# Context cross layer, self-attention and routed expert layer over two batches

A Trainium2 kernel in raw Bass, and a series of changes to it. Each change is traced through the code, then its result is given.

The kernel programs each engine by hand inside one `nc.Block()`, and counting semaphores carry every dependency between engines. Matmul operands are split into a high and a low float32r part: the scalar engine (for `ctxN_hi` the vector engine) writes the high part, and the vector engine or the GPSIMD engine subtracts it from the source to get the low part. A cross stage runs over context chunks, then for each batch an attention pipeline of `PIPE` steps scores 32 units, with softmax, turning, head output and the next projections staggered by fixed lags. Eight PSUM banks are shared by name between the stages, so one bank serves as score, projection, norm-turn and output space in turn. The experts follow in order, with the gate, up and down weights streamed through small slots that the sync engine reloads when the low-part semaphores allow it.

## The inputs

The reference program's inputs, by name, type and shape:

~~~text
x: float32 [2, 512, 512]
ctx_1024: float32 [2, 8192, 512]
L0_attn_Wq: float32 [512, 512]
L0_attn_Wkv: float32 [512, 128]
L0_attn_Wo: float32 [512, 512]
L0_attn_norm_w: float32 [512]
L0_attn_norm_b: float32 [512]
L0_attn_out_norm_w: float32 [512]
L0_attn_out_norm_b: float32 [512]
L0_ffn_router_w: float32 [8, 512]
L0_ffn_w_gate: float32 [8, 1024, 512]
L0_ffn_w_up: float32 [8, 1024, 512]
L0_ffn_w_down: float32 [8, 512, 1024]
~~~

## The kernel

This version passes the check below. Parts that the changes do not touch are left out, as marked.

~~~python
from contextlib import ExitStack
import concourse.bass as bass
from concourse import mybir
F32 = mybir.dt.float32
F32R = mybir.dt.float32r
ALU = mybir.AluOpType
ACT = mybir.ActivationFunctionType
AX_X = mybir.AxisListType.X
P = 128
EPS = 1e-5
JITTER = 2.0 * 0.01
LOWEST = -3.0e38
def build(nc, x, ctxN_in, ctxT_in, Wq, Wkv, Wo, norm_w, norm_b, out_norm_w, out_norm_b, routerT, gate_upT, downT, out):
    B, S, D = x.shape
    L = ctxN_in.shape[1]
    E, NF = gate_upT.shape[:2]
    DH = Wkv.shape[1] // 2
    HEADS = Wq.shape[1] // DH
    SCALE = float(DH) ** -0.5
    KD = D // P
    NT = B * S // P
    TB = NT // B
    NC = L // P
    T = B * S
    PAIRS = HEADS // 2
    UNITS = HEADS * TB
    assert B == 2 and D == 512 and S == 512 and DH == 64 and KD == TB and NC % 4 == 0 and NF == 8
    SLOTS = 5
    HEAD_STEPS = 8
    x_dram = x.rearrange("b (t p) d -> p (b t) d", p=P)
    out_dram = out.rearrange("b (t p) d -> p (b t) d", p=P)
    ctxN_pairs = ctxN_in.rearrange("b (j u p) d -> (b j) p u d", u=2, p=P)
    with ExitStack() as top:
        def sem(name):
            return top.enter_context(nc.semaphore(name))
        def sb(scope, name, shape, dt=F32):
            return scope.enter_context(nc.sbuf_tensor(name, shape, dt))
        def split_sb(scope, name, shape):
            return sb(scope, name + "_hi", shape, F32R), sb(scope, name + "_lo", shape, F32R)
        bank = [top.enter_context(nc.psum_tensor(f"bank{i}", [P, 512], F32)) for i in range(8)]
        TURN = bank[0:2]
        X1, ACC = bank[2:4], bank[4:8]
        SIM, HEAD_OUT = bank[2:4] + bank[6:7], bank[4:6]
        K_BANK, V_BANK = (bank[0], bank[7]), (bank[1], bank[6])
        Q_BANK = ((bank[2], bank[4], bank[5], bank[7]), (bank[7], bank[4], bank[5], bank[7]))
        NORM_BANKS = bank[7:8]
        Y_OF = (bank[2:4] + bank[0:2], bank[0:2] + bank[6:8])
        GATE, UP, DOWN_OUT = bank[2:4], bank[4:6], bank[6:8]
        x_res = sb(top, "x_res", [P, NT, D])
        xT_hi, xT_lo = split_sb(top, "xT", [P, KD, T])
        xn = sb(top, "xn", [P, TB, D])
        ident = sb(top, "ident", [P, P])
        rank = sb(top, "rank", [P, E])
        neg_half = sb(top, "neg_half", [P, TB])
        rw_raw = sb(top, "rw_raw", [P, KD, E])
        rw = sb(top, "rw", [P, KD, 2, E], F32R)
        NORMS = ("a", "b", "b2", "c", "y")
        stats = {n: sb(top, f"stats_{n}", [P, NT, 6]) for n in NORMS}
# ... lines 59 to 158 left out
        def f32(ap):
            return ap.bitcast(F32)
        def quarters(b):
            return b[:, :].rearrange("p (c q) -> p c q", c=4)
        def tile_cols(t):
            return slice(t * P, (t + 1) * P)
        USES = 1 + PAIRS
        LOS = 2 + 2 * PAIRS
        def split_to(p):
            return 2 + 2 * (p + 1)
        TURN_LAG, SPLIT_LAG = 5, 4
        OUT_LAG = SPLIT_LAG + TB + 2
        PIPE = UNITS + OUT_LAG
        def pair_out(u):
            w = u - OUT_LAG + 1
            return w // (2 * TB) if w >= 0 and w % (2 * TB) == 2 * TB - 1 else None
        ADD_AT, B_STAT_AT, B_FIRST_AT, B2_STAT_AT, B2_SHIFT_AT, B_BIAS_AT = 0, 3, 9, 10, 17, 21
        Y_STAT_AT, Y_SHIFT_AT, Y_ADD_AT, C_STAT_AT, C_NORM_AT = 3, 10, 15, 16, 26
        X_BIAS_AT = 22
        TURN_AT = (26, 30)
        Q_AT = {1: 2, 2: 7, 3: 15}
        KV_AT = 36
        def tile_at(u, first, every):
            t = (u - first) // every
            return t if u >= first and (u - first) % every == 0 and t < TB else None
        ADD_ORDER = (2, 0, 1, 3)
        def q_at(u):
            return [p for p in Q_AT if Q_AT[p] == u]
        def group(n, g):
            if n == "a":
                return (range(0, TB // 2), range(TB // 2, TB), range(TB, NT))[g]
            return range(TB * g, TB * g + TB)
        def hidden_order(e_first):
            return [(c, s) for s in range(2) for c in range(NF)] if e_first else [(c, s) for c in range(NF) for s in range(2)]
        NORM_TURN, LOGITS_AT, ROUTE_AT = NF - 1, NF, NF + 1
        CTX_TURN = ({5: (TB, TB + 1), 6: (TB + 2, TB + 3)}, {6: (0, 1), 7: (2, 3)})
        def landed_at(g):
            return 16 * (g // 4 + 1)
        block = top.enter_context(nc.Block())
        @block.sync
        def _(sp):
            def load_ctx(j, s):
                sp.dma_start(ctxT_raw[:, s], ctxT_in[bass.ds(j, 1)].rearrange("a p c f -> p (a c) f")).then_inc(ctxT_loaded[s], 16)
                sp.dma_start(ctxN_raw[:, s], ctxN_pairs[bass.ds(j, 1)].rearrange("a p u d -> p (a u) d")).then_inc(ctxN_loaded[s], 16)
# ... lines 203 to 220 left out
            def load_gate_up(q, m, slot, first=False):
                if not first:
                    sp.wait_ge(guT_lo_done, m - 1)
                sp.dma_start(gu_raw[:, slot], gate_upT_chunks[bass.ds(q, 1)].rearrange("a p m j f -> p (a m) j f")).then_inc(gu_loaded[slot], 16)
            def load_down(e, k, first=False):
                if not first:
                    sp.wait_ge(dnT_lo_done, NF * e + 2 * k - 2)
                sp.dma_start(down_raw[:, 2 * (k % 2):2 * (k % 2) + 2, :],
                             downT_pairs[bass.ds(NF // 2 * e + k, 1)].rearrange("a p c d -> p (a c) d")).then_inc(down_loaded[k % 2], 16)
            sp.wait_ge(proj_done, USES * B)
            for m in range(NF):
# ... lines 232 to 248 left out
        def _(pool):
# ... lines 250 to 256 left out
            def power(n, g):
                pool.wait_ge(norm_var[n], g + 1)
                tiles = slice(group(n, g).start, group(n, g).stop)
                nc.gpsimd.tensor_tensor(rstd[n][:, tiles], var_eps[n][:, tiles], neg_half[:, 0:len(group(n, g))],
                                        ALU.pow).then_inc(norm_rstd[n], 1)
            def ctx_lo(g, k):
                pool.wait_ge(ctxN_hi_done, g + 1)
                nc.gpsimd.tensor_tensor(ctxN_lo[:, k % 2, :], ctxN_raw[:, (k // 2) % 2, k % 2, :],
                                        f32(ctxN_hi[:, k % 2, :]), ALU.subtract).then_inc(ctxN_lo_done, 1)
            def weight_lo(k):
# ... lines 267 to 270 left out
                if k == 2 * KD - 1:
                    pool.wait_ge(w_hi_done, 2 * KD + 1)
                    nc.gpsimd.tensor_tensor(wkv_lo[:], wkv_raw[:], f32(wkv_hi[:]), ALU.subtract).then_inc(w_lo_done, 1)
            power("a", 0)
# ... lines 275 to 289 left out
            def x_bias(t):
                pool.wait_ge(b_plain, t + 1)
                nc.gpsimd.tensor_tensor(x_res[:, t, :], x_res[:, t, :], ob_row[:], ALU.add).then_inc(x_biased, 1)
# ... lines 293 to 303 left out
            def b_weight(t):
                pool.wait_ge(b_scaled, TB + t + 1)
                nc.gpsimd.tensor_tensor(xn[:, t, :], xn[:, t, :], nw_row[:], ALU.mult).then_inc(b_weighted, 1)
            def y_weight(t):
                pool.wait_ge(y_scaled, t + 1)
                nc.gpsimd.tensor_tensor(y_sb[:, t, :], y_sb[:, t, :], ow_row[:], ALU.mult).then_inc(y_weighted, 1)
# ... lines 310 to 328 left out
        def _(act):
            def xT_hi_tile(n, t, banks):
                act.wait_ge(xn_turned[n], t + 1)
                nc.scalar.activation(xT_hi[:, :, tile_cols(t)], quarters(banks[t % len(banks)]), ACT.Copy).then_inc(xT_hi_done[n], 1)
            for t in range(TB):
                xT_hi_tile("a", t, bank)
            def ctxT_hi_step(g, k, landed, first=False):
                act.wait_ge(ctxT_loaded[(k // 2) % 2], landed)
                if not first:
                    act.wait_ge(x1_done, g - 1)
                nc.scalar.activation(ctxT_hi[:, k % 2], ctxT_raw[:, (k // 2) % 2, :, tile_cols(k % 2)],
                                     ACT.Copy).then_inc(ctxT_hi_done, 1)
            def gelu_step(g, k, first=False):
                act.wait_ge(x1_done, g + 1)
                if not first:
                    act.wait_ge(hid_done, g - 1)
                nc.scalar.activation(activated[:, k % 2, :], X1[k % 2][:, :], ACT.Gelu_apprx_tanh).then_inc(gelu_done, 1)
            def hid_hi_step(g, k, first=False):
                act.wait_ge(hid_done, g + 1)
                if not first:
                    act.wait_ge(cross_done, g - 1)
                nc.scalar.activation(hidT_hi[:, k % 2, :], hid[:, k % 2, :], ACT.Copy).then_inc(hidT_hi_done, 1)
            def weight_hi(k):
                if k == 0:
                    act.wait_ge(w_loaded, 48)
                raw, hi = ((w_raw, wq_hi), (wo_raw, wo_hi))[k // KD]
                c = k % KD
                nc.scalar.activation(hi[:, c, :], raw[:, c, :], ACT.Copy).then_inc(w_hi_done, 1)
                if k == 2 * KD - 1:
                    nc.scalar.activation(wkv_hi[:], wkv_raw[:], ACT.Copy).then_inc(w_hi_done, 1)
            def cross_step(g, k, landed, ahead2=True, ahead1=True, first=False):
                if ahead2:
                    ctxT_hi_step(g + 2, k + 2, landed)
                if ahead1:
                    gelu_step(g + 1, k + 1, first)
                    hid_hi_step(g + 1, k + 1, first)
# ... lines 365 to 368 left out
            for b in range(B):
                g0 = b * NC
                for k in range(HEAD_STEPS):
                    for t in CTX_TURN[b].get(k, ()):
                        xT_hi_tile("ab"[b], t, TURN)
                    cross_step(g0 + k, k, landed_at(g0 + k + 2), first=(b == 0 and k == 0))
                    if b == 1:
                        weight_hi(k)
                with act.Fori(HEAD_STEPS // 4, NC // 4 - 1) as i:
                    for k in range(4):
                        cross_step(4 * i + (g0 + k), k, 16 * i + landed_at(g0 + k + 2))
                for k in range(NC - 4, NC):
                    last = b == B - 1
                    cross_step(g0 + k, k, landed_at(g0 + k + 2), ahead2=not last or k < NC - 2, ahead1=not last or k < NC - 1)
            def guT_hi_step(m, slot, landed, free=None):
                act.wait_ge(gu_loaded[slot], landed)
                if free is not None:
                    act.wait_ge(up_done, free)
                nc.scalar.activation(guT_hi[:, slot], gu_raw[:, slot], ACT.Copy).then_inc(guT_hi_done, 1)
            def k_hi(b):
                act.wait_ge(proj_done, USES * b + 1)
                ps = K_BANK[b]
                nc.scalar.activation(vT[DH:P, :], ps[DH:P, :], ACT.Copy).then_inc(vT_done, 1)
                for half in (slice(0, DH), slice(DH, P)):
                    nc.scalar.activation(kT_hi[half, :], ps[0:DH, :], ACT.Copy).then_inc(proj_hi_done, 1)
            def v_hi(b):
                act.wait_ge(v_turned, b + 1)
                if b == 1:
                    act.wait_ge(pv_done, HEADS)
                nc.scalar.activation(vp_hi[:, :, 1, :], V_BANK[b][:, 0:TB * DH].rearrange("p (t d) -> p t d", t=TB),
                                     ACT.Copy).then_inc(v_hi_done, 1)
            def q_hi(b, p):
                act.wait_ge(proj_done, USES * b + 2 + p)
                if b == 1:
                    if p < PAIRS - 1:
                        act.wait_ge(y_begun, 1)
                    else:
                        act.wait_ge(y_done, TB)
                for r, half in enumerate((slice(0, DH), slice(DH, P))):
                    nc.scalar.activation(q_o[half, p, r, :], Q_BANK[b][p][half, :], ACT.Copy,
                                         scale=SCALE).then_inc(proj_hi_done, 1)
            def y_copy(b):
                for t in range(TB):
                    act.wait_ge(y_done, TB * b + t + 1)
                    if b == 1:
                        act.wait_ge(self_added, t + 1)
                    nc.scalar.activation(y_sb[:, t, :], Y_OF[b][t][:, :], ACT.Copy).then_inc(y_copied, 1)
            def normalised(n, i, tile, done):
                act.wait_ge(norm_shift[n], 1)
                nc.scalar.activation(tile, tile, ACT.Identity, bias=shift[n][:, i:i + 1],
                                     scale=rstd[n][:, i:i + 1]).then_inc(done, 1)
# ... lines 420 to 422 left out
            for b in range(B):
# ... lines 424 to 426 left out
                for u in range(PIPE):
                    v = UNITS * b + u
                    if 0 <= u - SPLIT_LAG < UNITS:
# ... lines 430 to 433 left out
                        nc.scalar.activation(probT_hi[:, h % 2, :, tile_cols(i)], quarters(TURN[w % 2]),
                                             ACT.Copy).then_inc(probT_hi_done, 1)
                    if u < UNITS:
                        act.wait_ge(max_done, v + 1)
                        if v >= SLOTS:
                            act.wait_ge(prob_turned, v - SLOTS + 1)
                        nc.scalar.activation(prob[:, v % SLOTS, :], SIM[u % 3][:, :], ACT.Exp,
                                             bias=neg_max[:, v:v + 1], accum_out=row_sum[:, v:v + 1]).then_inc(exp_done, 1)
                    t = tile_at(u, (B2_SHIFT_AT, Y_SHIFT_AT)[b] + 1, 1)
                    if t is not None and b == 0:
                        normalised("b2", TB + t, xn[:, t, :], b_scaled)
                    elif t is not None:
                        normalised("y", t, y_sb[:, t, :], y_scaled)
                    for p in q_at(u):
                        q_hi(b, p)
                    t = tile_at(u, TURN_AT[b], 2)
                    if t is not None:
                        xT_hi_tile("bc"[b], (TB, 0)[b] + t, NORM_BANKS)
                    p = pair_out(u)
                    if p is not None:
                        act.wait_ge(pv_done, HEADS * b + 2 * p + 2)
                        nc.scalar.activation(q_o[:, p, 0, :], HEAD_OUT[p % 2][:, :], ACT.Copy).then_inc(oT_hi_done, 1)
                    if b == 0 and u == KV_AT:
                        k_hi(1)
                    if b == 0 and u == PIPE - 1:
                        v_hi(1)
                    if b == 1 and u == UNITS:
                        nc.scalar.activation(rw[:, :, 0, :], rw_raw[:], ACT.Copy).then_inc(rw_hi_done, 1)
                        for m in range(2):
                            guT_hi_step(m, m, 16)
            def dnT_hi_step(e, c, landed, first):
                act.wait_ge(down_loaded[(c // 2) % 2], landed)
                if not first:
                    act.wait_ge(down_done, NT * e)
                nc.scalar.activation(dnT_hi[:, c, :], down_raw[:, c % 4, :], ACT.Copy).then_inc(dnT_hi_done, 1)
            def silu_step(n, v, first):
                act.wait_ge(gate_done, v + 1)
                if not first:
                    act.wait_ge(act_done, v - 1)
                nc.scalar.activation(activated[:, n % 2, :], GATE[n % 2][:, :], ACT.Silu).then_inc(silu_done, 1)
            def hT_hi_step(c, s, n, v):
                act.wait_ge(act_done, v + 1)
                nc.scalar.activation(hT_hi[:, c, s * S:(s + 1) * S], hid[:, n % 2, :], ACT.Copy).then_inc(hT_hi_done, 1)
            def expert(e, first, last):
                for n, (c, s) in enumerate(hidden_order(first)):
                    v = 2 * NF * e + n
                    k = n - NF if first else n // 2
                    if first and n == NORM_TURN:
                        for t in range(TB, NT):
                            xT_hi_tile("c", t, Y_OF[1])
                    if first:
                        guT_hi_step(n + 2, n % 2, 16 * (n // 2 + 2), n + 1)
                    if k >= 0 and (first or n % 2 == 0):
                        dnT_hi_step(e, k, 32 * e + 16 * (k // 4 + 1), first)
                    silu_step(n, v, first and n < 2)
                    hT_hi_step(c, s, n, v)
                    if not first and n % 2 == 1 and not (last and k + 2 >= NF):
                        guT_hi_step(NF * e + NF + k + 2, k % 2, 64 * e + 16 * (NF // 2 + k // 2 + 2), v + 1)
                    if first and n == ROUTE_AT + 3:
                        act.wait_ge(route_gap, 1)
                        nc.scalar.activation(r_exp[:], r_gap[:], ACT.Exp, scale=-1.0).then_inc(route_exp, 1)
            y_copy(1)
            expert(0, True, False)
            with act.Fori(1, E - 1) as e:
                expert(e, False, False)
            expert(E - 1, False, True)
        @block.vector
        def _(dve):
            V = nc.vector
            def stat_tile(n, src, t):
                V.bn_stats(stats[n][:, t, :], src).then_inc(norm_stat[n], 1)
# ... lines 505 to 512 left out
            def shift_tiles(n, g):
                dve.wait_ge(norm_rstd[n], g + 1)
                tiles = slice(group(n, g).start, group(n, g).stop)
                V.scalar_tensor_tensor(shift[n][:, tiles], mv[n][:, tiles, 0], -1.0, rstd[n][:, tiles],
                                       ALU.mult, ALU.mult).then_inc(norm_shift[n], 1)
            def norm_tile(n, t, done):
                V.tensor_scalar(xn[:, t % TB, :], x_res[:, t, :], mv[n][:, t, 0:1], rstd[n][:, t:t + 1],
                                ALU.subtract, ALU.mult).then_inc(done, 1)
            def xT_lo_tile(n, t, banks):
                dve.wait_ge(xT_hi_done[n], t + 1)
                V.tensor_tensor(xT_lo[:, :, tile_cols(t)], quarters(banks[t % len(banks)]), f32(xT_hi[:, :, tile_cols(t)]),
                                ALU.subtract).then_inc(xT_lo_done[n], 1)
            def b_first(b, t):
                norm_tile("b", TB * b + t, b_plain)
            def b_second_stat(b, t):
                dve.wait_ge(b_plain, TB * b + t + 1)
                stat_tile("b2", xn[:, t, :], TB * b + t)
            def b_scale(t):
                V.scalar_tensor_tensor(xn[:, t, :], xn[:, t, :], mv["b2"][:, t, 0:1], nw_row[:],
                                       ALU.subtract, ALU.mult).then_inc(b_scaled, 1)
            def b_last(t):
                dve.wait_ge(b_scaled, t + 1)
                V.scalar_tensor_tensor(xn[:, t, :], xn[:, t, :], rstd["b2"][:, t:t + 1], nb_row[:],
                                       ALU.mult, ALU.add).then_inc(xn_ready["b"], 1)
# ... lines 537 to 547 left out
            def ctxT_lo_step(g, k):
                dve.wait_ge(ctxT_hi_done, g + 1)
                V.tensor_tensor(ctxT_lo[:, k % 2], ctxT_raw[:, (k // 2) % 2, :, tile_cols(k % 2)], f32(ctxT_hi[:, k % 2]),
                                ALU.subtract).then_inc(ctxT_lo_done, 1)
            def ctxN_hi_step(g, k, landed, first=False):
                dve.wait_ge(ctxN_loaded[(k // 2) % 2], landed)
                if not first:
                    dve.wait_ge(cross_done, g - 1)
                V.tensor_copy(ctxN_hi[:, k % 2, :], ctxN_raw[:, (k // 2) % 2, k % 2, :]).then_inc(ctxN_hi_done, 1)
            def hid_step(g, k, first=False):
                dve.wait_ge(gelu_done, g + 1)
                if not first:
                    dve.wait_ge(hidT_lo_done, g - 1)
                V.tensor_tensor(hid[:, k % 2, :], X1[k % 2][:, :], activated[:, k % 2, :], ALU.mult).then_inc(hid_done, 1)
            def hid_lo_step(g, k):
                dve.wait_ge(hidT_hi_done, g + 1)
                V.tensor_tensor(hidT_lo[:, k % 2, :], hid[:, k % 2, :], f32(hidT_hi[:, k % 2, :]),
                                ALU.subtract).then_inc(hidT_lo_done, 1)
# ... lines 566 to 601 left out
            def cross_step(g, k, landed, ahead2=True, ahead1=True, first=False):
                if ahead2:
                    ctxT_lo_step(g + 2, k + 2)
                if ahead1:
                    ctxN_hi_step(g + 1, k + 1, landed, first)
                    hid_step(g + 1, k + 1, first)
                    hid_lo_step(g + 1, k + 1)
# ... lines 609 to 613 left out
            for b in range(B):
# ... lines 615 to 628 left out
                for k in range(NC - 4, NC):
                    last = b == B - 1
                    cross_step(g0 + k, k, landed_at(g0 + k + 1), ahead2=not last or k < NC - 2, ahead1=not last or k < NC - 1)
            def guT_lo_step(m, slot):
                dve.wait_ge(guT_hi_done, m + 1)
                V.tensor_tensor(guT_lo[:, slot], gu_raw[:, slot], f32(guT_hi[:, slot]), ALU.subtract).then_inc(guT_lo_done, 1)
            def k_lo(b):
                dve.wait_ge(proj_hi_done, LOS * b + 2)
                for half in (slice(0, DH), slice(DH, P)):
                    V.tensor_tensor(kT_lo[half, :], K_BANK[b][0:DH, :], f32(kT_hi[0:DH, :]), ALU.subtract).then_inc(proj_lo_done, 1)
            def v_lo(b):
                dve.wait_ge(v_hi_done, b + 1)
                V.tensor_tensor(vp_lo[:, :, 1, :], V_BANK[b][:, 0:TB * DH].rearrange("p (t d) -> p t d", t=TB),
                                f32(vp_hi[:, :, 1, :]), ALU.subtract).then_inc(v_lo_done, 1)
            def q_lo(b, p):
                dve.wait_ge(proj_hi_done, LOS * b + split_to(p))
                for r, (own, other) in enumerate(((slice(0, DH), slice(DH, P)), (slice(DH, P), slice(0, DH)))):
                    V.scalar_tensor_tensor(q_o[other, p, r, :], Q_BANK[b][p][own, :], SCALE, f32(q_o[own, p, r, :]),
                                           ALU.mult, ALU.subtract).then_inc(proj_lo_done, 1)
            k_lo(0)
            q_lo(0, 0)
            v_lo(0)
            def b_behind(u):
                t = tile_at(u, ADD_AT, 1)
                if t is not None:
                    if t == 0:
                        dve.wait_ge(cross_done, B * NC)
# ... lines 656 to 677 left out
                if t is not None:
                    dve.wait_ge(b_weighted, t + 1)
                    V.tensor_tensor(xn[:, t, :], xn[:, t, :], nb_row[:], ALU.add).then_inc(xn_ready["b"], 1)
            def c_behind(u):
                t = tile_at(u, Y_STAT_AT, 1)
                if t is not None:
# ... lines 684 to 706 left out
            for b in range(B):
                if b == 1:
                    q_lo(1, 0)
                for u in range(PIPE):
                    v = UNITS * b + u
                    if u < UNITS:
                        dve.wait_ge(sim_done, v + 1)
                        V.tensor_reduce(neg_max[:, v:v + 1], SIM[u % 3][:, :], AX_X, ALU.max, negate=True).then_inc(max_done, 1)
                    if 0 <= u - 1 < UNITS:
                        dve.wait_ge(exp_done, v)
                        V.reciprocal(row_inv[:, v - 1:v], row_sum[:, v - 1:v]).then_inc(inv_done, 1)
                    if 0 <= u - SPLIT_LAG < UNITS:
                        w, i, h = v - SPLIT_LAG, (u - SPLIT_LAG) % TB, (u - SPLIT_LAG) // TB
                        dve.wait_ge(probT_hi_done, w + 1)
                        V.tensor_tensor(probT_lo[:, h % 2, :, tile_cols(i)], quarters(TURN[w % 2]),
                                        f32(probT_hi[:, h % 2, :, tile_cols(i)]), ALU.subtract).then_inc(probT_lo_done, 1)
                    (b_behind, c_behind)[b](u)
                    for p in q_at(u):
                        q_lo(b, p)
                    t = tile_at(u, TURN_AT[b] + 1, 2)
                    if t is not None:
                        xT_lo_tile("bc"[b], (TB, 0)[b] + t, NORM_BANKS)
                    p = pair_out(u - 1)
                    if p is not None:
                        dve.wait_ge(oT_hi_done, PAIRS * b + p + 1)
                        V.tensor_tensor(q_o[:, p, 1, :], HEAD_OUT[p % 2][:, :], f32(q_o[:, p, 0, :]),
                                        ALU.subtract).then_inc(oT_lo_done, 1)
                    if b == 0 and u == KV_AT:
                        k_lo(1)
                    if b == 1 and u == UNITS:
                        dve.wait_ge(rw_hi_done, 1)
                        V.tensor_tensor(rw[:, :, 1, :], rw_raw[:], f32(rw[:, :, 0, :]), ALU.subtract).then_inc(rw_lo_done, 1)
                        for m in range(2):
                            guT_lo_step(m, m)
                if b == 0:
                    v_lo(1)
            def over_experts(ap):
                return ap.unsqueeze(2).broadcast_to([P, NT, E])
            def route_parts():
                step = [0]
                def then(ins):
                    step[0] += 1
                    ins.then_inc(route_step, 1)
                    dve.wait_ge(route_step, step[0])
# ... lines 751 to 785 left out
            def hidden_step(c, s, n, v, first):
                dve.wait_ge(silu_done, v + 1)
                dve.wait_ge(up_done, v + 1)
                if not first:
                    dve.wait_ge(hT_lo_done, v - 1)
                V.tensor_tensor(hid[:, n % 2, :], UP[n % 2][:, :], activated[:, n % 2, :], ALU.mult).then_inc(act_done, 1)
                dve.wait_ge(hT_hi_done, v + 1)
                V.tensor_tensor(hT_lo[:, c, s * S:(s + 1) * S], hid[:, n % 2, :],
                                f32(hT_hi[:, c, s * S:(s + 1) * S]), ALU.subtract).then_inc(hT_lo_done, 1)
            def last_norm_part(n):
                tiles = range(TB, NT)
# ... lines 797 to 819 left out
                    dve.wait_ge(xn_turned["c"], TB)
                    for t in tiles:
                        norm_tile("c", t, xn_ready["c"])
            def expert(e, first, last):
                for n, (c, s) in enumerate(hidden_order(first)):
                    v = 2 * NF * e + n
                    k = n - NF if first else n // 2
                    if first and n == NORM_TURN:
                        for t in range(TB, NT):
                            xT_lo_tile("c", t, Y_OF[1])
                    if first and n == LOGITS_AT:
                        for half in range(2):
                            dve.wait_ge(logits_done, half + 1)
                            V.tensor_copy(logitT[:, half * S:(half + 1) * S], TURN[half][0:2 * E, :]).then_inc(logits_copied, 1)
                    if first:
                        guT_lo_step(n + 2, n % 2)
                    if k >= 0 and (first or n % 2 == 0):
                        dve.wait_ge(dnT_hi_done, NF * e + k + 1)
                        V.tensor_tensor(dnT_lo[:, k, :], down_raw[:, k % 4, :], f32(dnT_hi[:, k, :]),
                                        ALU.subtract).then_inc(dnT_lo_done, 1)
                    hidden_step(c, s, n, v, first and n < 2)
                    if first:
                        last_norm_part(n)
                        if ROUTE_AT <= n < ROUTE_AT + 5:
                            next(route)
                    elif n % 2 == 1 and not (last and k + 2 >= NF):
                        guT_lo_step(NF * e + (NF + k + 2), k % 2)
                if not first:
                    dve.wait_ge(combined, NT * e)
                V.tensor_copy(expert_w[:].unsqueeze(2), dense_w[:, :, bass.ds(e, 1)]).then_inc(weight_picked, 1)
                dve.wait_ge(weight_picked, e + 1)
                for t in range(NT):
                    dve.wait_ge(down_done, NT * e + (t + 1))
                    xt = x_res[:, t, :]
                    V.scalar_tensor_tensor(xt, DOWN_OUT[t % 2][:, :], expert_w[:, t:t + 1], xt,
                                           ALU.mult, ALU.add).then_inc(combined, 1)
            expert(0, True, False)
            with dve.Fori(1, E - 1) as e:
                expert(e, False, False)
            expert(E - 1, False, True)
        @block.tensor
        def _(pe):
            def product(out_ap, pairs, start=True, stop=True):
                n = len(pairs)
                for i, ((l_hi, l_lo), (r_hi, r_lo)) in enumerate(pairs):
                    nc.tensor.matmul(out_ap, l_lo, r_hi, start=start and i == 0, stop=False)
                    nc.tensor.matmul(out_ap, l_hi, r_lo, start=False, stop=False)
                    last = nc.tensor.matmul(out_ap, l_hi, r_hi, start=False, stop=stop and i == n - 1)
                return last
            def turn(dst, src):
                for i in range(4):
                    last = nc.tensor.transpose(dst[:, tile_cols(i)], src[:, tile_cols(i)], ident[:])
                return last
            def xn_turn(n, t, banks):
                pe.wait_ge(xn_ready[n], t + 1)
                if t >= len(banks):
                    pe.wait_ge(xT_lo_done[n], t - len(banks) + 1)
                turn(banks[t % len(banks)], xn[:, t % TB, :]).then_inc(xn_turned[n], 1)
            def xT_cols(c, lo, n):
                return xT_hi[:, c, lo:lo + n], xT_lo[:, c, lo:lo + n]
            pe.wait_ge(const_ready, 3 + E)
            for t in range(TB):
                xn_turn("a", t, bank)
            pe.wait_ge(xT_lo_done["a"], TB)
            def x1_step(b, g, k, first=False):
                pe.wait_ge(ctxT_lo_done, g + 1)
                if not first:
                    pe.wait_ge(hid_done, g - 1)
                product(X1[k % 2][:, :],
                        [((ctxT_hi[:, k % 2, c, :], ctxT_lo[:, k % 2, c, :]), xT_cols(c, b * S, S))
                         for c in range(KD)]).then_inc(x1_done, 1)
            def cross_out(g, k, start, stop):
                pe.wait_ge(hidT_lo_done, g + 1)
# ... lines 893 to 898 left out
            def k_and_v(b):
                pe.wait_ge(xT_lo_done["b"], TB * (b + 1))
                product(K_BANK[b][:, :], [((wkv_hi[:, c, :], wkv_lo[:, c, :]), xT_cols(c, b * S, S))
                                              for c in range(KD)]).then_inc(proj_done, 1)
            def v_turn(b):
                pe.wait_ge(vT_done, b + 1)
                for t in range(TB):
                    last = nc.tensor.transpose(V_BANK[b][:, t * DH:(t + 1) * DH], vT[DH:P, tile_cols(t)], ident[DH:P, DH:P])
                last.then_inc(v_turned, 1)
            def q_pair(b, p):
                if b == 0 and p == 0:
                    pe.wait_ge(hid_done, B * NC - 1)
                elif b == 0:
                    pe.wait_ge(cross_added, TB + 1 + p)
                elif p == 0:
                    pe.wait_ge(proj_lo_done, LOS + split_to(-1))
                elif p == PAIRS - 1:
                    pe.wait_ge(proj_lo_done, LOS + split_to(0))
                product(Q_BANK[b][p][:, :], [((wq_hi[:, c, tile_cols(p)], wq_lo[:, c, tile_cols(p)]), xT_cols(c, b * S, S))
                                                  for c in range(KD)]).then_inc(proj_done, 1)
            def cross_step(b, g, k, ahead1=True, start=False, stop=False, first=False):
                if ahead1:
                    x1_step(b, g + 1, k + 1, first)
                if b == 1 and start:
                    pe.wait_ge(cross_added, TB)
                cross_out(g, k, start, stop)
            x1_step(0, 0, 0, first=True)
            for b in range(B):
# ... lines 927 to 936 left out
                if b == 0:
                    pe.wait_ge(xT_lo_done["a"], NT)
                    cross_step(1, g0 + NC - 1, NC - 1, stop=True)
                else:
                    pe.wait_ge(w_lo_done, 2 * KD + 1)
                    k_and_v(0)
                    q_pair(0, 0)
                    cross_step(b, g0 + NC - 1, NC - 1, ahead1=False, stop=True)
                    v_turn(0)
            def y_begin(b):
                pe.wait_ge(oT_lo_done, PAIRS * (b + 1) - 1)
                for t in range(TB):
                    last = product(Y_OF[b][t][:, :],
                                   [((q_o[:, p, 0, tile_cols(t)], q_o[:, p, 1, tile_cols(t)]), (wo_hi[:, p, :], wo_lo[:, p, :]))
                                    for p in range(PAIRS - 1)], stop=False)
                last.then_inc(y_begun, 1)
            def y_end(b):
                pe.wait_ge(oT_lo_done, PAIRS * (b + 1))
                p = PAIRS - 1
                for t in range(TB):
                    product(Y_OF[b][t][:, :],
                            [((q_o[:, p, 0, tile_cols(t)], q_o[:, p, 1, tile_cols(t)]), (wo_hi[:, p, :], wo_lo[:, p, :]))],
                            start=False).then_inc(y_done, 1)
            pe.wait_ge(pads_zero, 4)
            for b in range(B):
                for u in range(PIPE):
                    v = UNITS * b + u
                    if u < UNITS:
                        h, i = u // TB, u % TB
                        if u % (2 * TB) == 0:
                            pe.wait_ge(proj_lo_done, LOS * b + split_to(h // 2))
                        if b == 1 and u < 3:
                            pe.wait_ge(y_copied, (1, 2, TB)[u])
# ... lines 970 to 972 left out
                        if u >= 3:
                            pe.wait_ge(exp_done, v - 2)
                        q = q_o[:, h // 2, h % 2, tile_cols(i)]
                        nc.tensor.matmul(SIM[u % 3][:, :], q, kT_lo[:], start=True, stop=False)
                        nc.tensor.matmul(SIM[u % 3][:, :], q, kT_hi[:], start=False, stop=True).then_inc(sim_done, 1)
                    if u >= OUT_LAG:
                        h, j = (u - OUT_LAG) // TB, (u - OUT_LAG) % TB
                        if j == 0:
                            pe.wait_ge(probT_lo_done, TB * (HEADS * b + h + 1))
                            n = PAIRS * b + h // 2
                            if h % 2 == 0 and n >= 2:
                                pe.wait_ge(oT_lo_done, n - 1)
                        pad = slice(1, 3) if h % 2 == 0 else slice(0, 2)
                        last = product(HEAD_OUT[(h // 2) % 2][:, :],
# ... lines 987 to 990 left out
                        if j == TB - 1:
                            last.then_inc(pv_done, 1)
                    if 0 <= u - TURN_LAG < UNITS:
                        w = v - TURN_LAG
                        pe.wait_ge(prob_done, w + 1)
                        if w >= 2:
                            pe.wait_ge(probT_lo_done, w - 1)
                        turn(TURN[w % 2], prob[:, w % SLOTS, :]).then_inc(prob_turned, 1)
                    t = tile_at(u, TURN_AT[b], 2)
                    if t is not None:
                        if t == 0:
                            pe.wait_ge(proj_lo_done, LOS * (b + 1))
                        xn_turn("bc"[b], (TB, 0)[b] + t, NORM_BANKS)
                    for p in q_at(u):
                        q_pair(b, p)
                    if b == 0 and u == KV_AT:
                        k_and_v(1)
                    if b == 0 and u == KV_AT + 2:
                        v_turn(1)
                if b == 0:
                    q_pair(1, 0)
                else:
                    pe.wait_ge(xT_lo_done["c"], TB)
                y_begin(b)
                y_end(b)
            def hidden(e, n, slot, s, first):
                v = 2 * NF * e + n
                if not (first and n < 2):
                    pe.wait_ge(act_done, v - 1)
                for kind, bank_of, done in ((0, GATE, gate_done), (1, UP, up_done)):
                    product(bank_of[n % 2][:, :],
                            [((guT_hi[:, slot, kind, j, :], guT_lo[:, slot, kind, j, :]), xT_cols(j, s * S, S))
                             for j in range(KD)]).then_inc(done, 1)
            def expert(e, first, last):
                for n, (c, s) in enumerate(hidden_order(first)):
                    if first:
                        if n == NORM_TURN:
                            pe.wait_ge(y_copied, NT)
                            for t in range(TB, NT):
                                xn_turn("c", t, Y_OF[1])
                        if n == LOGITS_AT:
                            pe.wait_ge(xT_lo_done["c"], NT)
                            pe.wait_ge(rw_lo_done, 1)
                            for half in range(2):
                                for j in range(KD):
                                    both = rw[:, j].rearrange("p r e -> p (r e)")
                                    x_hi, x_lo = xT_cols(j, half * S, S)
                                    nc.tensor.matmul(TURN[half][0:2 * E, :], both, x_lo, start=(j == 0), stop=False)
                                    last = nc.tensor.matmul(TURN[half][0:2 * E, :], both, x_hi, start=False, stop=(j == KD - 1))
                                last.then_inc(logits_done, 1)
                        if n == LOGITS_AT + 1:
                            pe.wait_ge(logits_copied, 2)
                            for t in range(NT):
                                last = nc.tensor.transpose(TURN[0][:, 2 * E * t:2 * E * (t + 1)], logitT[:, tile_cols(t)],
                                                           ident[0:2 * E, 0:2 * E])
                            last.then_inc(logits_turned, 1)
                        pe.wait_ge(guT_lo_done, n + 1)
                    elif n % 2 == 0:
                        pe.wait_ge(guT_lo_done, NF * e + (NF + c + 1))
                    slot = n % 2 if first else c % 2
                    hidden(e, n, slot, s, first)
                for t in range(NT):
                    if t == 0:
                        pe.wait_ge(dnT_lo_done, NF * e + NF)
                        pe.wait_ge(hT_lo_done, 2 * (NF * e + NF) - 1)
                    if t == TB:
                        pe.wait_ge(hT_lo_done, 2 * (NF * e + NF))
                    if not (first and t < 2):
                        pe.wait_ge(combined, NT * e + (t - 1))
                    product(DOWN_OUT[t % 2][:, :],
                            [((hT_hi[:, c, tile_cols(t)], hT_lo[:, c, tile_cols(t)]), (dnT_hi[:, c, :], dnT_lo[:, c, :]))
                             for c in range(NF)]).then_inc(down_done, 1)
            expert(0, True, False)
            with pe.Fori(1, E - 1) as e:
                expert(e, False, False)
            expert(E - 1, False, True)
def kernel(**inputs):
# ... lines 1068 to 1089 left out
    for name, a in laid.items():
        a = _np.ascontiguousarray(a)
        arrays[f"in_{name}"] = a
        args.append(nc.dram_tensor(f"in_{name}", a.shape, _mybir.dt.from_np(a.dtype), kind="ExternalInput").ap())
    out = nc.dram_tensor("out_x", given["x"].shape, F32, kind="ExternalOutput").ap()
# ... lines 1095 to 1098 left out
~~~

## The check

Each version is built for the chip and then run in the instruction-level simulator with its race detector on. The run must end, and the outputs must be finite and agree with the reference within bounds. A version can fail by a data race (a PSUM bank conflict among them), a semaphore race, a deadlock, NaN or inf, wrong values, a read of memory that it has not written, or a refusal by the build. The simulator fills memory that was never written with NaN and refuses most reads of bytes that still belong to an earlier tile.

## Change 1, to the kernel above

~~~diff
--- before.py
+++ after.py
@@ -640,9 +640,10 @@
                 dve.wait_ge(v_hi_done, b + 1)
                 V.tensor_tensor(vp_lo[:, :, 1, :], V_BANK[b][:, 0:TB * DH].rearrange("p (t d) -> p t d", t=TB),
                                 f32(vp_hi[:, :, 1, :]), ALU.subtract).then_inc(v_lo_done, 1)
-            def q_lo(b, p):
-                dve.wait_ge(proj_hi_done, LOS * b + split_to(p))
-                for r, (own, other) in enumerate(((slice(0, DH), slice(DH, P)), (slice(DH, P), slice(0, DH)))):
+            def q_lo(b, p, halves=(0, 1)):
+                for r in halves:
+                    dve.wait_ge(proj_hi_done, LOS * b + split_to(p) - 1 + r)
+                    own, other = slice(r * DH, (r + 1) * DH), slice((1 - r) * DH, (2 - r) * DH)
                     V.scalar_tensor_tensor(q_o[other, p, r, :], Q_BANK[b][p][own, :], SCALE, f32(q_o[own, p, r, :]),
                                            ALU.mult, ALU.subtract).then_inc(proj_lo_done, 1)
             k_lo(0)
~~~

The change gives `q_lo` a `halves` argument and replaces its single wait on `proj_hi_done` with one wait per half. Two things are to be checked: whether `proj_hi_done` at `LOS * b + split_to(p) - 1 + r` implies that half `r` of pair `p` has been written by `q_hi`, and whether `q_lo` on one half touches no partitions of `Q_BANK` or `q_o` that `q_hi` may still be using.

`k_lo` waits for `LOS * b + 2`, so the two key copies are the first two counts of each batch on `proj_hi_done`. Each `q_hi` then adds two, half 0 before half 1, which makes half `r` of pair `p` count `LOS * b + 2p + 3 + r`. `split_to(p)` is `2p + 4`, so `split_to(p) - 1 + r` gives the same number. `LOS` is 10, two key counts and eight pair counts, and `k_hi(1)` at step 36 follows the pairs at steps 2, 7 and 15. The awaited count is therefore the write of that half.

For `r` of 0, `q_lo` reads `Q_BANK[b][p]` and `q_o` on partitions 0 to 63 and writes `q_o[other, p, 0, :]` on 64 to 127. `q_hi` may still be in half 1, reading the bank on 64 to 127 and writing `q_o` at third index 1. The `q_o` bytes differ. The Trainium skill's page "PSUM — Partial Sum Buffer" states that two engines may use different 32-partition quadrants of a bank together. For `r` of 1, `q_hi` has finished. `proj_lo_done` still gains two per pair.

Verdict: it passes the check.

Result: the version passed the check.

## Change 2, on top of change 1

~~~diff
--- before.py
+++ after.py
@@ -43,7 +43,7 @@
         SIM, HEAD_OUT = bank[2:4] + bank[6:7], bank[4:6]
         K_BANK, V_BANK = (bank[0], bank[7]), (bank[1], bank[6])
         Q_BANK = ((bank[2], bank[4], bank[5], bank[7]), (bank[7], bank[4], bank[5], bank[7]))
-        NORM_BANKS = bank[7:8]
+        NORM_BANKS = ((bank[7], bank[5], bank[7], bank[6]), (bank[7], bank[6], bank[7], bank[6]))
         Y_OF = (bank[2:4] + bank[0:2], bank[0:2] + bank[6:8])
         GATE, UP, DOWN_OUT = bank[2:4], bank[4:6], bank[6:8]
         x_res = sb(top, "x_res", [P, NT, D])
@@ -397,15 +397,16 @@
                     act.wait_ge(pv_done, HEADS)
                 nc.scalar.activation(vp_hi[:, :, 1, :], V_BANK[b][:, 0:TB * DH].rearrange("p (t d) -> p t d", t=TB),
                                      ACT.Copy).then_inc(v_hi_done, 1)
-            def q_hi(b, p):
+            def q_hi(b, p, halves=(0, 1)):
                 act.wait_ge(proj_done, USES * b + 2 + p)
                 if b == 1:
                     if p < PAIRS - 1:
                         act.wait_ge(y_begun, 1)
                     else:
                         act.wait_ge(y_done, TB)
-                for r, half in enumerate((slice(0, DH), slice(DH, P))):
-                    nc.scalar.activation(q_o[half, p, r, :], Q_BANK[b][p][half, :], ACT.Copy,
+                for r in halves:
+                    own = slice(r * DH, (r + 1) * DH)
+                    nc.scalar.activation(q_o[own, p, r, :], Q_BANK[b][p][own, :], ACT.Copy,
                                          scale=SCALE).then_inc(proj_hi_done, 1)
             def y_copy(b):
                 for t in range(TB):
@@ -444,11 +445,12 @@
                         normalised("b2", TB + t, xn[:, t, :], b_scaled)
                     elif t is not None:
                         normalised("y", t, y_sb[:, t, :], y_scaled)
-                    for p in q_at(u):
-                        q_hi(b, p)
+                    for r in range(2):
+                        for p in q_at(u - r):
+                            q_hi(b, p, (r,))
                     t = tile_at(u, TURN_AT[b], 2)
                     if t is not None:
-                        xT_hi_tile("bc"[b], (TB, 0)[b] + t, NORM_BANKS)
+                        xT_hi_tile("bc"[b], (TB, 0)[b] + t, NORM_BANKS[b])
                     p = pair_out(u)
                     if p is not None:
                         act.wait_ge(pv_done, HEADS * b + 2 * p + 2)
@@ -722,11 +724,12 @@
                         V.tensor_tensor(probT_lo[:, h % 2, :, tile_cols(i)], quarters(TURN[w % 2]),
                                         f32(probT_hi[:, h % 2, :, tile_cols(i)]), ALU.subtract).then_inc(probT_lo_done, 1)
                     (b_behind, c_behind)[b](u)
-                    for p in q_at(u):
-                        q_lo(b, p)
+                    for r in range(2):
+                        for p in q_at(u - 1 - r):
+                            q_lo(b, p, (r,))
                     t = tile_at(u, TURN_AT[b] + 1, 2)
                     if t is not None:
-                        xT_lo_tile("bc"[b], (TB, 0)[b] + t, NORM_BANKS)
+                        xT_lo_tile("bc"[b], (TB, 0)[b] + t, NORM_BANKS[b])
                     p = pair_out(u - 1)
                     if p is not None:
                         dve.wait_ge(oT_hi_done, PAIRS * b + p + 1)
@@ -1001,7 +1004,13 @@
                     if t is not None:
                         if t == 0:
                             pe.wait_ge(proj_lo_done, LOS * (b + 1))
-                        xn_turn("bc"[b], (TB, 0)[b] + t, NORM_BANKS)
+                        if (b, t) == (0, 1):
+                            pe.wait_ge(oT_lo_done, 2)
+                        if NORM_BANKS[b][t] is SIM[2]:
+                            pe.wait_ge(exp_done, UNITS * b + UNITS - 2)
+                        if t >= 2:
+                            pe.wait_ge(xT_lo_done["bc"[b]], (TB, 0)[b] + t - 1)
+                        xn_turn("bc"[b], (TB, 0)[b] + t, NORM_BANKS[b])
                     for p in q_at(u):
                         q_pair(b, p)
                     if b == 0 and u == KV_AT:
~~~

The change gives each batch its own four-entry `NORM_BANKS`, adds waits before `xn_turn`, and spreads the halves of `q_hi` and `q_lo` over successive steps. Two things are to be checked: whether each bank in `NORM_BANKS` has had its last earlier reader finish before `xn_turn` writes it, and whether the increments of `proj_hi_done` and `proj_lo_done` still match the counts awaited for each half.

In batch 0, tile 0 takes `bank[7]` after `proj_lo_done` reaches 10, which follows the last `q_lo` on it. Tile 1 takes `bank[5]`, which is `HEAD_OUT[1]`; `oT_lo_done` at 2 follows both reads of pair 1. Pair 3 writes that bank from step 34, and tile 3 at step 32 has waited for `xT_lo_done["b"]` at 6, which covers the reads of tile 1. Tile 2 waits for 5, which frees `bank[7]`. Tile 3 takes `bank[6]`, which is `SIM[2]`, last scored by unit 29; its `Exp` is count 30, the value awaited.

In batch 1, `proj_lo_done` at 20 clears `bank[7]`. Tiles 1 and 3 take `bank[6]` and wait for `exp_done` at 62, unit 29 again. Tiles 2 and 3 wait for `xT_lo_done["c"]` at 1 and 2. Every last reader is covered. The next writers of banks 6 and 7 wait as well: `k_and_v(1)`, ahead of `v_turn(1)`, for `xT_lo_done["b"]` at 8, and `y_begin(1)` stands behind `xT_lo_done["c"]` at 4.

`q_hi` now runs its halves at steps 2 and 3, 7 and 8, 15 and 16. Pairs never interleave, so half `r` of pair `p` stays count `LOS * b + 2p + 3 + r`, which `q_lo` awaits one step later. `proj_lo_done` still gains two per pair, ahead of the scores at steps 8, 16 and 24.

Verdict: it passes the check.

Result: the version passed the check.

## Change 3, on top of change 2

~~~diff
--- before.py
+++ after.py
@@ -1006,7 +1006,7 @@
                             pe.wait_ge(proj_lo_done, LOS * (b + 1))
                         if (b, t) == (0, 1):
                             pe.wait_ge(oT_lo_done, 2)
-                        if NORM_BANKS[b][t] is SIM[2]:
+                        if t == TB - 1:
                             pe.wait_ge(exp_done, UNITS * b + UNITS - 2)
                         if t >= 2:
                             pe.wait_ge(xT_lo_done["bc"[b]], (TB, 0)[b] + t - 1)
~~~

The change makes the tensor engine's `exp_done` wait before `xn_turn` depend on `t == TB - 1` instead of on the bank being `SIM[2]`. Two things are to be checked: whether the tile-3 turn of each batch follows the last `Exp` read of `SIM[2]`, and whether the tile-1 turn of batch 1 into `bank[6]` is ordered after that batch's last `Exp` read of it.

Tile 3 of both batches lies in `bank[6]`, because `NORM_BANKS[0][3]` and `NORM_BANKS[1][3]` both name it. With `TB` of 4 the new condition is true there, and the wait is for `exp_done` at 30 and at 62. Units use `SIM[u % 3]`, so the last unit in `SIM[2]` is 29, whose `Exp` makes exactly those counts. Tile 3 is ordered.

`NORM_BANKS[1][1]` is `bank[6]` as well. Its turn comes at `u` of 32, since `TURN_AT[1]` is 30 and tiles are two steps apart. The condition is false for `t` of 1, so other waits must cover the `Exp` of unit 29, count 62. The last score, at `u` of 31, waits for `exp_done` at `v - 2`, which is 61. At step 32 `prob_done` is awaited at 60, for unit 59 of the running count, two before the unit in question. `xn_ready["c"]` at 2 counts normalised tiles and no `Exp`.

The tensor engine may thus write `bank[6]` while the scalar engine still reads its scores. The Trainium skill's PSUM page calls two engines on one bank and quadrant a collision that the hardware does not arbitrate.

Verdict: it fails with a data race.

Result: the version failed with a data race.

~~~text
PsumBankConflict: PSUM bank conflict (core 0): PE WRITE(bank6) and the earlier Activation READ(bank6) both use PSUM bank 6, partitions 0-31, and nothing orders them: the earlier instruction is Activation instruction #571 and engine PE is only synchronized with Activation instructions through #570. Two engines may not access one 2048-byte PSUM bank within the same 32-partition quadrant at the same time, reads included and whether or not their bytes overlap (here partitions 0-127 on Activation and 0-127 on PE): the bank is one single-ported RAM per partition and the hardware does not arbitrate. On trn2 the NEFF runs to completion and NRT reports TRAINIUM_NC_ERROR_TYPE_PSUM_COLLISION (NRT_EXEC_COMPLETED_WITH_ERR, code 1004), a colliding read can return corrupted data and a colliding Activation or DVE write is mostly dropped; measured for every pairing of a PE write, an Activation read or write and a DVE read or write in one block, clean across quadrants and across banks. Order the two with a semaphore wait, or put them on different banks. (neuron-cc's scheduler fences such pairs, in a pass concourse does not run; Tile serializes the accesses to each PSUM bank.)
[cut]
~~~

## Change 4, on top of change 2

~~~diff
--- before.py
+++ after.py
@@ -404,9 +404,8 @@
                         act.wait_ge(y_begun, 1)
                     else:
                         act.wait_ge(y_done, TB)
-                for r in halves:
-                    own = slice(r * DH, (r + 1) * DH)
-                    nc.scalar.activation(q_o[own, p, r, :], Q_BANK[b][p][own, :], ACT.Copy,
+                for r, half in enumerate((slice(0, DH), slice(DH, P))):
+                    nc.scalar.activation(q_o[half, p, r, :], Q_BANK[b][p][half, :], ACT.Copy,
                                          scale=SCALE).then_inc(proj_hi_done, 1)
             def y_copy(b):
                 for t in range(TB):
~~~

The change makes the loop in `q_hi` run over both partition halves on every call, leaving its `halves` argument unused. Two things are to be checked: whether each value of `proj_hi_done` awaited in `q_lo` and `k_lo` stands for the write it is meant to follow, and whether every `q_hi` write to `q_o` is ordered against the reads of the same half by `q_lo` and the score matmuls.

The step loop calls `q_hi(b, p, (r,))` twice per pair, at `Q_AT[p]` and one step later. Each call now runs both halves, so pairs 1 to 3 add four counts to `proj_hi_done` instead of two. Pair 1 of batch 0 makes 5 and 6 at step 2, and again 7 and 8 at step 3. `q_lo(0, 2, (0,))` waits for 7 and `k_lo(1)` for 12, counts that no longer stand for their writes. Those waits come at steps 8 and 36.

Pair 1 fails before them. At step 3 the vector engine runs `q_lo(0, 1, (0,))`, whose wait for 5 was met at step 2, and reads `bank[4]` on partitions 0 to 63. At step 3 the scalar engine repeats half 0 of the same pair, reading `bank[4]` on the same partitions and rewriting `q_o[0:64, 1, 0, :]`. Its wait on `proj_done` at 3 already holds, and its `Exp` there waits for `max_done` at 4, issued ahead of that `q_lo`.

Neither read is ordered after the other. The Trainium skill's PSUM page counts two reads by different engines in one bank and quadrant as a collision. The score matmuls at step 8 come later.

Verdict: it fails with a data race.

Result: the version failed with a data race.

~~~text
PsumBankConflict: PSUM bank conflict (core 0): Activation READ(bank4) and the earlier DVE READ(bank4) both use PSUM bank 4, partitions 0-31, and nothing orders them: the earlier instruction is DVE instruction #603 and engine Activation is only synchronized with DVE instructions through #599. Two engines may not access one 2048-byte PSUM bank within the same 32-partition quadrant at the same time, reads included and whether or not their bytes overlap (here partitions 0-63 on DVE and 0-63 on Activation): the bank is one single-ported RAM per partition and the hardware does not arbitrate. On trn2 the NEFF runs to completion and NRT reports TRAINIUM_NC_ERROR_TYPE_PSUM_COLLISION (NRT_EXEC_COMPLETED_WITH_ERR, code 1004), a colliding read can return corrupted data and a colliding Activation or DVE write is mostly dropped; measured for every pairing of a PE write, an Activation read or write and a DVE read or write in one block, clean across quadrants and across banks. Order the two with a semaphore wait, or put them on different banks. (neuron-cc's scheduler fences such pairs, in a pass concourse does not run; Tile serializes the accesses to each PSUM bank.)
[cut]
~~~

## Change 5, on top of change 2

~~~diff
--- before.py
+++ after.py
@@ -26,7 +26,7 @@
     UNITS = HEADS * TB
     assert B == 2 and D == 512 and S == 512 and DH == 64 and KD == TB and NC % 4 == 0 and NF == 8
     SLOTS = 5
-    HEAD_STEPS = 8
+    HEAD_STEPS = 12
     x_dram = x.rearrange("b (t p) d -> p (b t) d", p=P)
     out_dram = out.rearrange("b (t p) d -> p (b t) d", p=P)
     ctxN_pairs = ctxN_in.rearrange("b (j u p) d -> (b j) p u d", u=2, p=P)
@@ -176,7 +176,7 @@
         Y_STAT_AT, Y_SHIFT_AT, Y_ADD_AT, C_STAT_AT, C_NORM_AT = 3, 10, 15, 16, 26
         X_BIAS_AT = 22
         TURN_AT = (26, 30)
-        Q_AT = {1: 2, 2: 7, 3: 15}
+        Q_AT = {1: 2, 2: 12, 3: 18}
         KV_AT = 36
         def tile_at(u, first, every):
             t = (u - first) // every
@@ -191,7 +191,7 @@
         def hidden_order(e_first):
             return [(c, s) for s in range(2) for c in range(NF)] if e_first else [(c, s) for c in range(NF) for s in range(2)]
         NORM_TURN, LOGITS_AT, ROUTE_AT = NF - 1, NF, NF + 1
-        CTX_TURN = ({5: (TB, TB + 1), 6: (TB + 2, TB + 3)}, {6: (0, 1), 7: (2, 3)})
+        CTX_TURN = ({5: (TB, TB + 1), 6: (TB + 2, TB + 3)}, {8: (0, 1), 9: (2, 3)})
         def landed_at(g):
             return 16 * (g // 4 + 1)
         block = top.enter_context(nc.Block())
@@ -372,7 +372,7 @@
                     for t in CTX_TURN[b].get(k, ()):
                         xT_hi_tile("ab"[b], t, TURN)
                     cross_step(g0 + k, k, landed_at(g0 + k + 2), first=(b == 0 and k == 0))
-                    if b == 1:
+                    if b == 1 and k < 2 * KD:
                         weight_hi(k)
                 with act.Fori(HEAD_STEPS // 4, NC // 4 - 1) as i:
                     for k in range(4):
@@ -494,6 +494,8 @@
                     if first and n == ROUTE_AT + 3:
                         act.wait_ge(route_gap, 1)
                         nc.scalar.activation(r_exp[:], r_gap[:], ACT.Exp, scale=-1.0).then_inc(route_exp, 1)
+            for m in range(2):
+                guT_hi_step(m, m, 16)
             y_copy(1)
             expert(0, True, False)
             with act.Fori(1, E - 1) as e:
@@ -737,11 +739,9 @@
                                         ALU.subtract).then_inc(oT_lo_done, 1)
                     if b == 0 and u == KV_AT:
                         k_lo(1)
-                    if b == 1 and u == UNITS:
+                    if b == 1 and u == UNITS + TB:
                         dve.wait_ge(rw_hi_done, 1)
                         V.tensor_tensor(rw[:, :, 1, :], rw_raw[:], f32(rw[:, :, 0, :]), ALU.subtract).then_inc(rw_lo_done, 1)
-                        for m in range(2):
-                            guT_lo_step(m, m)
                 if b == 0:
                     v_lo(1)
             def over_experts(ap):
@@ -827,7 +827,7 @@
             def expert(e, first, last):
                 for n, (c, s) in enumerate(hidden_order(first)):
                     v = 2 * NF * e + n
-                    k = n - NF if first else n // 2
+                    k = n - NF + 1 if first else n // 2
                     if first and n == NORM_TURN:
                         for t in range(TB, NT):
                             xT_lo_tile("c", t, Y_OF[1])
@@ -837,7 +837,7 @@
                             V.tensor_copy(logitT[:, half * S:(half + 1) * S], TURN[half][0:2 * E, :]).then_inc(logits_copied, 1)
                     if first:
                         guT_lo_step(n + 2, n % 2)
-                    if k >= 0 and (first or n % 2 == 0):
+                    if 0 <= k < NF and (first or n % 2 == 0):
                         dve.wait_ge(dnT_hi_done, NF * e + k + 1)
                         V.tensor_tensor(dnT_lo[:, k, :], down_raw[:, k % 4, :], f32(dnT_hi[:, k, :]),
                                         ALU.subtract).then_inc(dnT_lo_done, 1)
@@ -857,6 +857,8 @@
                     xt = x_res[:, t, :]
                     V.scalar_tensor_tensor(xt, DOWN_OUT[t % 2][:, :], expert_w[:, t:t + 1], xt,
                                            ALU.mult, ALU.add).then_inc(combined, 1)
+            for m in range(2):
+                guT_lo_step(m, m)
             expert(0, True, False)
             with dve.Fori(1, E - 1) as e:
                 expert(e, False, False)
@@ -1062,7 +1064,7 @@
                 for t in range(NT):
                     if t == 0:
                         pe.wait_ge(dnT_lo_done, NF * e + NF)
-                        pe.wait_ge(hT_lo_done, 2 * (NF * e + NF) - 1)
+                        pe.wait_ge(hT_lo_done, NF if first else 2 * (NF * e + NF) - 1)
                     if t == TB:
                         pe.wait_ge(hT_lo_done, 2 * (NF * e + NF))
                     if not (first and t < 2):
~~~

The change lengthens the unrolled head, moves several steps, adds `guT_hi_step` calls before `y_copy(1)`, and advances the first expert's `dnT_lo` subtraction by one step. Two things are to be checked: whether the `dnT_hi_done` count awaited there can be reached before the scalar engine needs that step's `act_done`, and whether `guT_hi_done` counts each chunk once, with no `guT_hi` slot rewritten under a reader.

The vector engine uses `k = n - NF + 1`, so at `n` of 7 it waits for `dnT_hi_done` at 1 before its `hidden_step`. The scalar engine keeps `k = n - NF`, so its first `dnT_hi_step` is at `n` of 8, behind the `hT_hi_step` of step 7. That one waits for `act_done` at 8, which the vector engine gives only in `hidden_step` of step 7, behind its own wait. The circle closes, but only in step 7 of the first expert.

The first two gate and up chunks come before `expert(0, True, False)`. The scalar engine still converts chunks 0 and 1 at `u == UNITS` of batch 1, taking `guT_hi_done` to 2, and the new loop converts them again with `free` unset. The vector engine's `guT_lo_step(0, 0)` now stands after its pipeline and waits for `guT_hi_done` at 1, met by the first conversion.

So the second write of `guT_hi[:, 0]` and the read in `guT_lo_step(0, 0)` are unordered: the reader waits for count 1 and the repeat is count 3. The slot is rewritten under its reader, a data race met before the circle.

Verdict: it fails with a data race.

Result: the version failed with a data race.

~~~text
RaceCondition: Single-core race (core 0)
READ(guT_hi) without proper synchronization with prior op WRITE(guT_hi) which is Activation instruction #589, but this READ is only synchronized with Activation instructions through #588.
Prior Instruction I-1502 : ACT Activation wait:S[gu_loaded0]>=16 out=[dt.float32r@guT_hi_set:[[2048, 128], [1, 1024]]] in=[dt.float32@gu_raw_set:[[2048, 128], [1, 1024]], 0, 1, 0] func=ActivationFunctionType.Copy  update:S[guT_hi_done]++1
Current Instruction I-3116 : DVE TensorTensor wait:S[guT_hi_done]>=1 out=[dt.float32r@guT_lo_set:[[2048, 128], [1, 1024]]] in=[dt.float32@gu_raw_set:[[2048, 128], [1, 1024]], dt.float32@guT_hi_set:[[2048, 128], [1, 1024]]] op=AluOpType.subtract  update:S[guT_lo_done]++1
~~~
